# A change to a kernel

A Trainium2 kernel in Tile for eight cores. Each change is traced through the code before it is run; then its result is given, and at the end why.

## The inputs

From the reference program:

~~~python
kernel_name = 'mk_decoder_postln_d1_seqx_r2_f0848a'
~~~

The reference program's inputs, by name, type and shape, before any split over the cores:

~~~text
x: bfloat16 [16, 256, 2048]
ctx_4096: bfloat16 [16, 256, 2048]
L0_attn_bv_q: bfloat16 [4, 512]
L0_attn_bv_k: bfloat16 [4, 512]
L0_attn_bv_v: bfloat16 [4, 512]
L0_xattn_Wq: bfloat16 [512, 256]
L0_xattn_Wk: bfloat16 [512, 256]
L0_xattn_Wv: bfloat16 [512, 256]
L0_xattn_Wo: bfloat16 [256, 512]
L0_xattn_bo: bfloat16 [256]
L0_xattn_g: bfloat16 [1, 256, 1]
L0_ffn_router_w: bfloat16 [4, 2048]
L0_ffn_A: bfloat16 [4, 16, 2048]
L0_ffn_B: bfloat16 [4, 2048, 16]
~~~

## The kernel

This version passes the check below. Parts that the changes do not touch are left out, as marked.

~~~python
import random
from concourse import mybir, bass
from concourse.masks import make_identity
from concourse.libnrt import PhysicalAddress, get_dma_mask_from_physical, logical_to_physical_core_id
BF = mybir.dt.bfloat16
F32 = mybir.dt.float32
A = mybir.AluOpType
AF = mybir.ActivationFunctionType
AX = mybir.AxisListType
ET = mybir.EngineType
NB = 2
T = 256
D = 2048
H = 4
EPS = 1e-5
BANKS = 8
def input_shard_spec():
    c8 = ("core_a", "core_b", "hbm")
    return {"x": (c8, None, None), "ctx_4096": (c8, None, None)}
def _phys(logical):
    return logical_to_physical_core_id(logical, 0, trn_type="TRN2")
class Obj:
    def __init__(self, plan, name, alloc=None, slot=None, t=None):
        self.name, self.alloc, self.t = name, alloc, t
        self.writer, self.readers, self.touch = {}, {}, set()
        self.base = set()
        self.psum = False
        if slot is not None:
            prev = plan.slots.get(slot)
            if prev is not None:
                self.prev = prev
                self.base = prev.touch
            plan.slots[slot] = self
class Plan:
    def __init__(self):
        self.ops, self.slots = [], {}
    def op(self, forms, r=(), w=(), alloc=(), after=(), lat=0.0):
        i = len(self.ops)
        deps = set(after)
        def norm(x):
            return x if isinstance(x, tuple) else (x, None)
        for x in r:
            o, p = norm(x)
            for k in (list(o.writer) if p is None else [p, None]):
                if k in o.writer:
                    deps.add(o.writer[k])
            deps |= o.base
            o.readers.setdefault(p, set()).add(i)
            o.touch.add(i)
        for x in w:
            o, p = norm(x)
            deps |= o.base
            for k in (set(o.writer) | set(o.readers) if p is None else {p, None}):
                if k in o.writer:
                    deps.add(o.writer[k])
                deps |= o.readers.get(k, set())
            if p is None:
                o.writer, o.readers = {None: i}, {}
            else:
                o.writer[p] = i
                o.readers[p] = set()
            o.touch.add(i)
        deps.discard(i)
        self.ops.append(dict(i=i, forms=forms, deps=deps, alloc=list(alloc), lat=lat, objs=[norm(x)[0] for x in list(r) + list(w)]))
        return i
# ... lines 66 to 99 left out
        def arm(i):
            est[i] = []
            for f in ops[i]["forms"]:
                rt = 0.0
                for d in ops[i]["deps"]:
                    t = done[d] + (0.12 if eng_of[d] == f[0] else 0.2)
                    if t > rt:
                        rt = t
                est[i].append((rt, f))
# ... lines 109 to 166 left out
        return dict(finish=max(done), order=order, start=start, done=done, eng=eng_of, where=where)
# ... lines 168 to 214 left out
        self.finish = best["finish"]
        return best["order"]
def kernel(tc, ins, outs):
    nc = tc.nc
    V, S, G, PE, SP = nc.vector, nc.scalar, nc.gpsimd, nc.tensor, nc.sync
    x, ctx, out = ins["x"], ins["ctx_4096"], outs[0]
    rsd = [nc.dram_tensor(f"rsd{k}", [8, 1024], BF) for k in range(2)]
    rx = [nc.dram_tensor(f"rx{k}", [7, 128, D], BF) for k in range(4)]
    with (
        tc.tile_pool(name="const", bufs=1) as cp,
        tc.tile_pool(name="main", bufs=1) as up,
        tc.tile_pool(name="psum", bufs=1, space=bass.MemoryType.PSUM) as pp,
        tc.collective(replica_groups=[list(range(8))], shared_outs=[r[:] for r in rx], sems=4) as cc,
    ):
        plan = Plan()
        op = plan.op
        def sb(name, shape, dtype=BF, slot=None):
            tag = slot or name
            return Obj(plan, name, lambda: up.tile(list(shape), dtype, name=name, tag=tag, bufs=1), slot)
        def ps(name, n=512, dtype=F32):
            o = Obj(plan, name)
            o.psum = True
            o.alloc = lambda: pp.tile([128, n], dtype, name=name, tag=f"bank{o.bank}", bufs=1)
            return o
        def psb(name):
            return ps(name, 1024, BF)
        def have(t, name):
            return Obj(plan, name, t=t)
        def pe(cost, fn, **k):
            return op([("PE", cost, fn)], **k)
        def dve(cost, fn, **k):
            return op([("DVE", cost, fn)], **k)
        def act(cost, fn, **k):
            return op([("ACT", cost, fn)], **k)
        def pool(cost, fn, **k):
            return op([("POOL", cost, fn)], **k)
        def evac(ca, cd, fn, **k):
            return op([("ACT", ca, lambda: fn(S.copy)), ("DVE", cd, lambda: fn(V.tensor_copy))], **k)
        def load(cost, fn, w):
            return op([("LOAD", cost, fn)], w=w, lat=2.9)
# ... lines 255 to 261 left out
        def v4(o, lo, a):
            return o.t[:, lo:lo + 1024].rearrange("p (a c) -> p a c", a=a)
        def wk_raw(): return v4(raw0, 0, 4)
        def wq_raw(): return v4(raw0, 1024, 4)
        def wo_raw(): return v4(raw0, 2048, 2)
        def wv(): return v4(raw0, 3072, 4)
        def ld_in(o, src, i):
            return lambda: SP.dma_start(out=o.t[:, :, i * 1024:i * 1024 + 1024],
                                        in_=src.rearrange("(a p) d -> p a d", p=128)[:, :, i * 1024:i * 1024 + 1024])
        def ld_bv():
            for i, nm in enumerate(("q", "k", "v")):
                S.dma_start(out=bvr.t[16 * i:16 * i + 16, :],
                            in_=ins[f"L0_attn_bv_{nm}"].rearrange("h (a p) -> (h a) p", p=128))
        def ld_w(dst, nm):
            return lambda: SP.dma_start(out=dst(), in_=ins[nm].rearrange("(a p) c -> p a c", p=128))
        def ld_small():
            with nc.allow_non_contiguous_dma(reason="two 256-element vectors"):
                SP.dma_start(out=bog.t[:, 0, :], in_=ins["L0_xattn_bo"].rearrange("(a p) -> p a", p=128))
                SP.dma_start(out=bog.t[:, 1, :], in_=ins["L0_xattn_g"].rearrange("o (a p) u -> p (o a u)", p=128))
        def ld_a():
            SP.dma_start(out=raw1.t[0:64, 0:D], in_=ins["L0_ffn_A"].rearrange("e r f -> (e r) f"))
            SP.dma_start(out=raw1.t[64:68, 0:D], in_=ins["L0_ffn_router_w"][:, :])
        def ld_b():
            SP.dma_start(out=raw1.t[:, D:D + 1024].rearrange("p (e l r) -> p e l r", e=4, l=16),
                         in_=ins["L0_ffn_B"].rearrange("e (p l) r -> p e l r", l=16))
# ... lines 287 to 306 left out
        ident = cp.tile([128, 128], BF, name="ident")
        ones = cp.tile([128, 128], BF, name="ones")
        mask = cp.tile([128, 384], BF, name="mask")
        blk = cp.tile([128, 2], BF, name="blk")
        mhalf = cp.tile([128, 1], F32, name="mhalf")
        ind = cp.tile([128, 8, 128], BF, name="ind")
        rsb = [cp.tile([128, 4, 32], BF, name=f"rsb{i}") for i in range(2)]
        tri = cp.tile([128, 4, 4], F32, name="tri")
        def constants():
# ... lines 316 to 330 left out
            e1 = cp.tile([128, 16], BF, name="e1")
            V.tensor_add(e1[:], ident[:, 0:16], ident[:, 32:48])
            e2 = cp.tile([128, 16], BF, name="e2")
# ... lines 334 to 339 left out
        def warmup():
            for i in range(36):
                PE.matmul(warm.t[:], lhsT=ones[:], rhs=ones[:], start=True, stop=True)
# ... lines 343 to 350 left out
        def f_bsg():
            V.tensor_scalar(bsg.t[:], bvT.t[:], 0.0, 2.0, A.is_ge, A.mult)
            V.tensor_scalar(bsg.t[:], bsg.t[:], -1.0, None, A.add)
            V.tensor_mul(wsg.t[:], bsg.t[:, 0:16], bsg.t[:, 16:32])
        dve(0.5, f_bsg, r=[bvT], w=[bsg, wsg])
        pe(0.06, lambda: PE.matmul(tal.t[:], lhsT=ones[:], rhs=babs.t[:], start=True, stop=True), r=[babs], w=[tal], alloc=[tal])
        def f_al():
            V.reduce_sum(alpha.t[:], tal.t[:].rearrange("p (g a) -> p g a", a=4), axis=AX.X)
            V.scalar_tensor_tensor(ch.t[:], alpha.t[:, 0:4], 2.0 * (512 ** -0.5) / (512.0 * 512.0), alpha.t[:, 4:8], A.mult, A.mult)
            V.tensor_scalar(av.t[:], alpha.t[:, 8:12], 0.5 / 512.0, None, A.mult)
        dve(0.5, f_al, r=[tal], w=[alpha, ch, av])
        def f_sgn():
            V.tensor_scalar(sgn.t[:], sgn.t[:], 0.0, 2.0, A.is_ge, A.mult)
            V.tensor_scalar(sgn.t[:], sgn.t[:], -1.0, None, A.add)
        dve(1.3, f_sgn, r=[sgn], w=[sgn])
        wkT = sb("wkT", (128, 2, 512)); wqT = sb("wqT", (128, 2, 512)); woT = sb("woT", (128, 4, 256))
        def wtr(name, dst, srcs, part):
            p = psb(name)
            def tr():
                for i, s_ in enumerate(srcs()):
                    PE.transpose(p.t[:, i * 128:i * 128 + 128], s_, ident[:])
            pe(0.54, tr, r=[(raw0, part)], w=[p], alloc=[p])
            evac(0.95, 0.62, lambda cpy: cpy(dst.t[:].rearrange("p a b -> p (a b)"), p.t[:]), r=[p], w=[dst])
        pT = sb("pT", (128, 2, 8, 256))
        def load_wk():
            wtr("t_wk", wkT, lambda: [wk_raw()[:, o, c * 128:c * 128 + 128] for c in range(2) for o in range(4)], "wk")
        def load_wq():
            wtr("t_wq", wqT, lambda: [wq_raw()[:, o, c * 128:c * 128 + 128] for c in range(2) for o in range(4)], "wq")
        def load_p():
            wtr("t_wo", woT, lambda: [wo_raw()[:, o, a * 128:a * 128 + 128] for a in range(4) for o in range(2)], "wo")
            for hp in range(4):
                q2 = [ps(f"pp{hp}{i}") for i in range(2)]
                def mm(hp=hp, q2=q2):
                    for ct in range(2):
                        for i in range(2):
                            PE.matmul(q2[i].t[:, ct * 256:ct * 256 + 256], lhsT=wv()[64 * i:64 * i + 64, hp, ct * 128:ct * 128 + 128],
                                      rhs=woT.t[64 * i:64 * i + 64, hp, :], start=True, stop=True, tile_position=(64 * i, 0))
                pe(0.4, mm, r=[(raw0, "wv"), woT], w=q2, alloc=q2)
                for i in range(2):
                    evac(0.5, 0.65, lambda cpy, hp=hp, i=i, q2=q2: cpy(pT.t[:, :, 2 * hp + i, :], q2[i].t[:].rearrange("p (c o) -> p c o", c=2)),
                         r=[q2[i]], w=[(pT, 2 * hp + i)])
        aT = sb("aT", (128, 16, 68)); bT = sb("bT", (64, D))
        def b_lm(): return raw1.t[:, D + 1024:2 * D].rearrange("p (l e r) -> p l e r", l=16, e=4)
        def load_ffn():
            for half in range(2):
                p = psb(f"t_a{half}")
                def tr(half=half, p=p):
                    for i in range(8):
                        f = half * 8 + i
                        PE.transpose(p.t[:, i * 68:(i + 1) * 68], raw1.t[0:68, f * 128:f * 128 + 128], ident[0:68, 0:68])
                pe(0.4, tr, r=[(raw1, "a")], w=[p], alloc=[p])
                evac(0.55, 0.38, lambda cpy, half=half, p=p: cpy(aT.t[:, half * 8:half * 8 + 8, :].rearrange("p a b -> p (a b)"), p.t[:, 0:544]),
                     r=[p], w=[(aT, half)])
            pool(1.0, lambda: G.tensor_copy(b_lm().rearrange("p l e r -> p e l r"), raw1.t[:, D:D + 1024].rearrange("p (e l r) -> p e l r", e=4, l=16)),
                 r=[(raw1, "b")], w=[(raw1, "lm")])
            for half in range(2):
                p = psb(f"t_b{half}")
                def tr(half=half, p=p):
                    for i in range(8):
                        PE.transpose(p.t[0:64, i * 128:i * 128 + 128], b_lm()[:, half * 8 + i].rearrange("p e r -> p (e r)"), ident[:])
                pe(0.54, tr, r=[(raw1, "lm")], w=[p], alloc=[p])
                dve(1.15, lambda half=half, p=p: V.tensor_copy(bT.t[:].rearrange("k (p l) -> k l p", l=16)[:, half * 8:half * 8 + 8, :],
                                                               p.t[0:64, :].rearrange("k (l p) -> k l p", p=128)),
                    r=[p], w=[(bT, half)])
        bo = sb("bo", (128, 2), F32); g16 = sb("g16", (128, 2), F32)
        def f_bog():
            V.tensor_copy(bo.t[:], bog.t[:, 0, :])
            V.tensor_scalar(g16.t[:], bog.t[:, 1, :], 16.0, None, A.mult)
        dve(0.2, f_bog, r=[bog], w=[bo, g16])
        junk = sb("junk", (128, 512))
        class Norm:
            def __init__(self, name, pre, key):
                self.name, self.pre, self.key = name, pre, key
                self.sums = sb(name + "_s", (128, 4), F32)
                self.ssq = sb(name + "_q", (128, 4), F32)
            def square(self, i):
                act(0.58, lambda: S.activation(junk.t[:], self.pre()[:, i * 512:i * 512 + 512], AF.Square, accum_out=self.ssq.t[:, i:i + 1]),
                    r=[self.key(i)], w=[(self.ssq, i), (junk, self.name + str(i))])
            def finish(self, extra_w=()):
                st = sb(self.name + "_st", (128, 5), F32)
                scr = sb(self.name + "_scr", (128, 8), F32)
                def a():
                    V.tensor_scalar(scr.t[:, 0:4], self.sums.t[:], -1.0 / D, 0.0, A.mult, A.add, accum_out=st.t[:, 0:1])
                    V.tensor_scalar(st.t[:, 1:2], st.t[:, 0:1], -1.0, None, A.mult)
                dve(0.3, a, r=[self.sums], w=[(scr, 0), (st, 0)])
                def b():
                    V.tensor_scalar(scr.t[:, 4:8], self.ssq.t[:], 1.0 / D, 0.0, A.mult, A.add, accum_out=st.t[:, 2:3])
                    V.scalar_tensor_tensor(st.t[:, 3:4], st.t[:, 0:1], st.t[:, 1:2], st.t[:, 2:3], A.mult, A.add)
                    V.tensor_scalar(st.t[:, 3:4], st.t[:, 3:4], 0.0, EPS, A.max, A.add)
                dve(0.55, b, r=[self.ssq, (st, 0)], w=[(scr, 1), (st, 1)])
                pool(0.55, lambda: G.tensor_tensor(st.t[:, 4:5], st.t[:, 3:4], mhalf[:, 0:1], A.pow), r=[(st, 1)], w=[(st, 2)])
                for i in range(2):
                    def ap(e, i=i):
                        sl = self.pre()[:, i * 1024:i * 1024 + 1024]
                        e.tensor_scalar(sl, sl, st.t[:, 0:1], st.t[:, 4:5], A.add, A.mult)
                    ks = [self.key(2 * i), self.key(2 * i + 1)]
                    op([("DVE", 0.46, lambda ap=ap: ap(V)), ("POOL", 1.25, lambda ap=ap: ap(G))], r=ks + [(st, 0), (st, 2)], w=ks)
        tanhs = []
        def attn(b):
            xb = xs[b]
            xT = sb(f"xT{b}", (128, 16, 256), slot="xT")
            xw = sb(f"xw{b}", (128, 16, 256), slot="xw")
            v = sb(f"v{b}", (128, 2, D), slot="v")
            at = sb(f"at{b}", (128, 4, 384), slot="at")
            for g in range(4):
                p = psb(f"t_x{b}{g}")
                def tr(g=g, p=p):
                    for i in range(4):
                        for tt in range(2):
                            PE.transpose(p.t[:, (i * 2 + tt) * 128:(i * 2 + tt) * 128 + 128],
                                         xb.t[:, tt, (g * 4 + i) * 128:(g * 4 + i) * 128 + 128], ident[:])
                pe(0.54, tr, r=[(xb, g // 2)], w=[p], alloc=[p])
                evac(0.95, 0.62, lambda cpy, g=g, p=p: cpy(xT.t[:, g * 4:g * 4 + 4, :].rearrange("p a b -> p (a b)"), p.t[:]), r=[p], w=[(xT, g)])
                def sg(g=g):
                    for i in range(4):
                        db = g * 4 + i
                        V.tensor_scalar(xw.t[:, db, :], xT.t[:, db, :], wsg.t[:, db:db + 1], None, A.mult)
                dve(0.8, sg, r=[(xT, g), wsg], w=[(xw, g)])
            for tt in range(2):
                for hf in range(2):
                    def vm(e, tt=tt, hf=hf):
                        sl = slice(hf * 1024, hf * 1024 + 1024)
                        e.tensor_tensor(v.t[:, tt, sl], xb.t[:, tt, sl], sgn.t[:, sl], A.mult)
                    op([("DVE", 0.6, lambda vm=vm: vm(V)), ("POOL", 2.15, lambda vm=vm: vm(G))], r=[(xb, hf), sgn], w=[(v, (tt, hf))])
            for h in range(H):
                sc = ps(f"sc{b}{h}", 384)
                def mm(h=h, sc=sc):
                    for st in range(2):
                        for k in range(4):
                            db = h * 4 + k
                            PE.matmul(sc.t[:, 256 * st:256 * st + (256 if st == 0 else 128)],
                                      lhsT=xw.t[:, db, st * 128:st * 128 + 128], rhs=xT.t[:, db, st * 128:256],
                                      start=(k == 0), stop=(k == 3))
                pe(0.82, mm, r=[(xT, h), (xw, h)], w=[sc], alloc=[sc])
                th = sb(f"th{b}{h}", (128, 384), slot=f"th{h % 2}")
                def tanh(h=h, sc=sc, th=th):
                    S.activation(th.t[:], sc.t[:], AF.Tanh, scale=ch.t[:, h:h + 1])
                tanhs.append(act(0.45, tanh, r=[sc, ch], w=[th]))
                dve(0.48, lambda h=h, th=th: V.scalar_tensor_tensor(at.t[:, h, :], th.t[:], 1.0, mask[:], A.add, A.mult), r=[th], w=[(at, h)])
            x1 = sb(f"x1_{b}", (128, 2, D))
            for tt in range(2):
                ln = Norm(f"ln1_{b}{tt}", lambda tt=tt: x1.t[:, tt], lambda i, tt=tt: (x1, (tt, i)))
                for h in range(H):
                    p = ps(f"av{b}{tt}{h}")
                    def mm(tt=tt, h=h, p=p):
                        for st in range(tt + 1):
                            c0 = 0 if tt == 0 else (128 if st == 0 else 256)
                            PE.matmul(p.t[:], lhsT=at.t[:, h, c0:c0 + 128], rhs=v.t[:, st, h * 512:h * 512 + 512], start=(st == 0), stop=(st == tt))
                    pe(0.27 * (tt + 1), mm, r=[(at, h)] + [(v, (st, h // 2)) for st in range(tt + 1)], w=[p], alloc=[p])
                    def ad(tt=tt, h=h, p=p, ln=ln):
                        sl = slice(h * 512, h * 512 + 512)
                        V.scalar_tensor_tensor(x1.t[:, tt, sl], p.t[:], av.t[:, h:h + 1], xb.t[:, tt, sl], A.mult, A.add,
                                               accum_out=ln.sums.t[:, h:h + 1])
                    dve(0.66, ad, r=[p, av, (xb, h // 2)], w=[(x1, (tt, h)), (ln.sums, h)])
                    ln.square(h)
                ln.finish()
            return x1
        def ctx_path(b):
            c = cs[b]
            cT = sb(f"cT{b}", (128, 16, 256), slot="cT")
            ek = [sb(f"ek{b}{i}", (128, 8, 512), slot=f"ek{i}") for i in range(2)]
            gacc = [ps(f"gacc{b}{i}") for i in range(2)]
            for g in range(4):
                p = psb(f"t_c{b}{g}")
                def tr(g=g, p=p):
                    for i in range(4):
                        for ct in range(2):
                            PE.transpose(p.t[:, (i * 2 + ct) * 128:(i * 2 + ct) * 128 + 128],
                                         c.t[:, ct, (g * 4 + i) * 128:(g * 4 + i) * 128 + 128], ident[:])
                pe(0.54, tr, r=[(c, g // 2)], w=[p], alloc=[p])
                evac(0.95, 0.62, lambda cpy, g=g, p=p: cpy(cT.t[:, g * 4:g * 4 + 4, :].rearrange("p a b -> p (a b)"), p.t[:]), r=[p], w=[(cT, g)])
                for i in range(4):
                    nt = g * 4 + i
                    p = ps(f"k{b}{nt}")
                    def mm(nt=nt, p=p):
                        for ct in range(2):
                            PE.matmul(p.t[:], lhsT=c.t[:, ct, nt * 128:nt * 128 + 128], rhs=wkT.t[:, ct, :], start=(ct == 0), stop=(ct == 1))
                    pe(0.54, mm, r=[(c, g // 2), wkT], w=[p], alloc=[p])
                    act(0.48, lambda nt=nt, p=p: S.activation(ek[nt // 8].t[:, nt % 8, :], p.t[:], AF.Exp), r=[p], w=[(ek[nt // 8], nt)])
                    def gm(nt=nt):
                        for ct in range(2):
                            PE.matmul(gacc[ct].t[:], lhsT=cT.t[:, nt, ct * 128:ct * 128 + 128], rhs=ek[nt // 8].t[:, nt % 8, :],
                                      start=(nt == 0), stop=(nt == 15))
                    pe(0.54, gm, r=[(cT, g), (ek[nt // 8], nt)], w=gacc, alloc=gacc if nt == 0 else ())
            zp = ps(f"z{b}", 4)
            def z():
                for ot in range(4):
                    for nt in range(16):
                        PE.matmul(zp.t[:, ot:ot + 1], lhsT=ek[nt // 8].t[:, nt % 8, ot * 128:ot * 128 + 128],
                                  rhs=ones[:, 0:1], start=(nt == 0), stop=(nt == 15))
            pe(1.7, z, r=ek, w=[zp], alloc=[zp])
            rz = sb(f"rz{b}", (128, 4), F32)
            dve(0.1, lambda: V.reciprocal(rz.t[:], zp.t[:]), r=[zp], w=[rz])
            gT = sb(f"gT{b}", (128, 2, 512), slot="gT")
            for ct in range(2):
                evac(0.5, 0.63, lambda cpy, ct=ct: cpy(gT.t[:, ct, :], gacc[ct].t[:]), r=[gacc[ct]], w=[(gT, ct)])
            mT = sb(f"mT{b}", (128, 4, 256))
            for ot in range(4):
                mp = ps(f"m{b}{ot}", 256)
                def mm(ot=ot, mp=mp):
                    for i in range(2):
                        h = 2 * ot + i
                        for ct in range(2):
                            PE.matmul(mp.t[64 * i:64 * i + 64, :], lhsT=gT.t[:, ct, h * 64:h * 64 + 64], rhs=pT.t[:, ct, h, :],
                                      start=(ct == 0), stop=(ct == 1), tile_position=(0, 64 * i))
                pe(0.35, mm, r=[gT, (pT, 2 * ot), (pT, 2 * ot + 1)], w=[mp], alloc=[mp])
                dve(0.4, lambda ot=ot, mp=mp: V.tensor_scalar(mT.t[:, ot, :], mp.t[:], rz.t[:, ot:ot + 1], 0.125, A.mult, A.mult), r=[mp, rz], w=[(mT, ot)])
            return mT
        def q_path(b, x1):
            sl = ("eqA", "eqB") if b == 0 else ("xT", "xw")
            eq = [sb(f"eq{b}{i}", (128, 2, D), slot=sl[i]) for i in range(2)]
            stp = ps(f"st{b}", 128)
            def stv(): return stp.t[:].rearrange("p (m h n) -> p m h n", m=2, h=8)
            for np_ in range(2):
                for i in range(2):
                    c = np_ * 2 + i
                    for ot in range(4):
                        p = ps(f"q{b}{c}{ot}")
                        def mm(c=c, ot=ot, p=p):
                            for ct in range(2):
                                PE.matmul(p.t[:], lhsT=wqT.t[:, ct, ot * 128:ot * 128 + 128], rhs=x1.t[:, ct, c * 512:c * 512 + 512],
                                          start=(ct == 0), stop=(ct == 1))
                        pe(0.54, mm, r=[wqT, (x1, (0, c)), (x1, (1, c))], w=[p], alloc=[p])
                        act(0.48, lambda c=c, ot=ot, p=p: S.activation(eq[ot // 2].t[:, ot % 2, c * 512:c * 512 + 512], p.t[:], AF.Exp),
                            r=[p], w=[(eq[ot // 2], (ot, 2 * c)), (eq[ot // 2], (ot, 2 * c + 1))])
                    def st(np_=np_, i=i):
                        for n2 in range(4):
                            nt = i * 4 + n2
                            n0 = np_ * 1024 + nt * 128
                            for ot in range(4):
                                PE.matmul(stv()[:, np_, 2 * ot:2 * ot + 2, nt], lhsT=eq[ot // 2].t[:, ot % 2, n0:n0 + 128], rhs=blk[:], start=True, stop=True)
                    pe(0.48, st, r=[(eq[ot // 2], (ot, 2 * c + u)) for ot in range(4) for u in range(2)], w=[(stp, c)],
                       alloc=[stp] if c == 0 else ())
                tr_ = psb(f"t_rs{b}{np_}")
                if b == 1:
                    r = have(rsb[np_], f"rsb{np_}")
                    def rc(np_=np_, r=r):
                        with nc.allow_low_precision(reason="softmax reciprocals as a bf16 matmul operand"):
                            V.reciprocal(r.t[:, :, 0:16].rearrange("p j (h i) -> p j h i", i=2),
                                         stp.t[:, np_ * 64:np_ * 64 + 64].rearrange("p (h j i) -> p j h i", h=8, j=4))
                    dve(0.48, rc, r=[(stp, 2 * np_), (stp, 2 * np_ + 1)], w=[r])
                    pe(0.1, lambda r=r, p=tr_: PE.transpose(p.t[:, 0:128], r.t[:].rearrange("p j k -> p (j k)"), ident[:]), r=[r], w=[tr_], alloc=[tr_])
                    rT = sb(f"rT{b}{np_}", (128, 128))
                    dve(0.14, lambda rT=rT, p=tr_: V.tensor_copy(rT.t[:], p.t[:, 0:128]), r=[tr_], w=[rT])
                    for j in range(4):
                        for otp in range(2):
                            rb = ps(f"rb{b}{np_}{otp}{j}")
                            def mm(otp=otp, j=j, rb=rb, rT=rT):
                                for o2 in range(2):
                                    for i in range(2):
                                        c0 = o2 * 256 + i * 128
                                        PE.matmul(rb.t[:, c0:c0 + 128], lhsT=ind[32 * j:32 * j + 32, (otp * 2 + o2) * 2 + i, :],
                                                  rhs=rT.t[32 * j:32 * j + 32, :], start=True, stop=True, tile_position=(32 * j, 0))
                            pe(0.31, mm, r=[rT], w=[rb], alloc=[rb])
                            def ml(np_=np_, otp=otp, j=j, rb=rb):
                                n0 = np_ * 1024 + j * 256
                                e = eq[otp].t[:, :, n0:n0 + 256]
                                V.tensor_mul(e, e, rb.t[:].rearrange("p (o n) -> p o n", o=2))
# ... lines 609 to 612 left out
                def rc(np_=np_, rs=rs):
                    with nc.allow_low_precision(reason="softmax reciprocals as a bf16 factor"):
                        V.reciprocal(rs.t[:], stp.t[:, np_ * 64:np_ * 64 + 64])
                dve(0.48, rc, r=[(stp, 2 * np_), (stp, 2 * np_ + 1)], w=[rs])
                pe(0.1, lambda rs=rs, p=tr_: PE.transpose(p.t[0:64, 0:128], rs.t[:], ident[:]), r=[rs], w=[tr_], alloc=[tr_])
                rT = sb(f"rT{b}{np_}", (64, 128))
                dve(0.14, lambda rT=rT, p=tr_: V.tensor_copy(rT.t[:], p.t[0:64, 0:128]), r=[tr_], w=[rT])
                rb = sb(f"rb{b}{np_}", (128, 4, 1024), slot="rb")
                d = rsd[np_]
                def wr(d=d, rT=rT):
                    SP.dma_start(out=d[:, :].rearrange("h (n p) -> (h n) p", p=128), in_=rT.t[:])
                def rd(d=d, rb=rb):
                    for h2 in range(2):
                        SP.dma_start(out=rb.t[64 * h2:64 * h2 + 64],
                                     in_=d[:, :].rearrange("(o t) n -> t o n", t=2)[h2].partition_broadcast(64))
# ... lines 628 to 630 left out
                for otp in range(2):
                    def ml(np_=np_, otp=otp, rb=rb):
                        e = eq[otp].t[:, :, np_ * 1024:np_ * 1024 + 1024]
                        V.tensor_mul(e, e, rb.t[:, 2 * otp:2 * otp + 2, :])
                    ks = [(eq[otp], (otp * 2 + o2, np_ * 4 + j)) for o2 in range(2) for j in range(4)]
                    dve(1.15, ml, r=[rb] + ks, w=ks)
            return eq
        def xout(b, x1, qn, mT):
            t = sb(f"t{b}", (128, 2, D), slot=f"xin{b}")
            sq = sb(f"sq{b}", (128, 2, D), slot=f"cin{b}")
            ln = [Norm(f"ln2_{b}{o}", lambda o=o: t.t[:, o], lambda i, o=o: (t, (o, i))) for o in range(2)]
            for c in range(4):
                sl = slice(c * 512, c * 512 + 512)
                for o in range(2):
                    p = ps(f"o{b}{c}{o}")
                    def mm(o=o, p=p, sl=sl):
                        for ot in range(4):
                            PE.matmul(p.t[:], lhsT=mT.t[:, ot, o * 128:o * 128 + 128], rhs=qn[ot // 2].t[:, ot % 2, sl],
                                      start=(ot == 0), stop=(ot == 3))
                    pe(1.07, mm, r=[mT] + [(qn[ot // 2], (ot, 2 * c + u)) for ot in range(4) for u in range(2)], w=[p], alloc=[p])
                    op([("ACT", 0.57, lambda o=o, p=p, sl=sl: S.activation(t.t[:, o, sl], p.t[:], AF.Identity, bias=bo.t[:, o:o + 1])),
                        ("DVE", 0.66, lambda o=o, p=p, sl=sl: V.tensor_scalar(t.t[:, o, sl], p.t[:], bo.t[:, o:o + 1], None, A.add))],
                       r=[p, bo], w=[(t, (o, c))])
                def f_sq(e, sl=sl):
                    e.tensor_tensor(sq.t[:, :, sl], t.t[:, :, sl], t.t[:, :, sl], A.mult)
                ks = [(t, (o, c)) for o in range(2)]
                op([("DVE", 0.6, lambda f=f_sq: f(V)), ("POOL", 2.2, lambda f=f_sq: f(G))], r=ks, w=[(sq, c)])
                ss = ps(f"ss{b}{c}")
                def mm(sl=sl, ss=ss):
                    for ct in range(2):
                        PE.matmul(ss.t[:], lhsT=ones[:], rhs=sq.t[:, ct, sl], start=(ct == 0), stop=(ct == 1))
                pe(0.54, mm, r=[(sq, c)], w=[ss], alloc=[ss])
                lg = sb(f"lnss{b}{c}", (128, 512), F32, slot=f"lnss{c % 2}")
                rbc = sb(f"rbc{b}{c}", (128, 512), slot=f"rbc{c % 2}")
                def f_ln(lg=lg, ss=ss):
                    S.activation(lg.t[:], ss.t[:], AF.Ln)
                act(0.5, f_ln, r=[ss], w=[lg], after=[table])
                act(0.5, lambda lg=lg, rbc=rbc: S.activation(rbc.t[:], lg.t[:], AF.Exp, scale=-0.5), r=[lg], w=[rbc])
                def tm(sl=sl, rbc=rbc):
                    V.tensor_scalar(rbc.t[:], rbc.t[:], 1e12, None, A.min)
                    V.tensor_mul(t.t[:, :, sl], t.t[:, :, sl], rbc.t[:].unsqueeze(1).to_broadcast([128, 2, 512]))
                dve(0.95, tm, r=[rbc] + ks, w=[rbc] + ks)
                for o in range(2):
                    def ad(o=o, c=c, sl=sl):
                        V.scalar_tensor_tensor(t.t[:, o, sl], t.t[:, o, sl], g16.t[:, o:o + 1], x1.t[:, o, sl], A.mult, A.add,
                                               accum_out=ln[o].sums.t[:, c:c + 1])
                    dve(0.66, ad, r=[(t, (o, c)), g16, (x1, (o, c))], w=[(t, (o, c)), (ln[o].sums, c)])
                    ln[o].square(c)
            for o in range(2):
                ln[o].finish()
            return t
        sends, stored = [], []
        def ffn(b, x2, tt):
            k = b * 2 + tt
            x2T = sb(f"x2T{k}", (128, 16, 128), slot=f"x2T{k % 2}")
            for g in range(2):
                p = psb(f"t_x2{k}{g}")
                def tr(g=g, p=p):
                    for i in range(8):
                        f = g * 8 + i
                        PE.transpose(p.t[:, i * 128:i * 128 + 128], x2.t[:, tt, f * 128:f * 128 + 128], ident[:])
                pe(0.54, tr, r=[(x2, (tt, 2 * g)), (x2, (tt, 2 * g + 1))], w=[p], alloc=[p])
                evac(0.95, 0.62, lambda cpy, g=g, p=p: cpy(x2T.t[:, g * 8:g * 8 + 8, :].rearrange("p a b -> p (a b)"), p.t[:]), r=[p], w=[(x2T, g)])
            mp = ps(f"mid{k}", 68)
            def mm():
                for f in range(16):
                    PE.matmul(mp.t[:], lhsT=x2T.t[:, f, :], rhs=aT.t[:, f, :], start=(f == 0), stop=(f == 15))
            pe(0.7, mm, r=[x2T, aT], w=[mp], alloc=[mp])
            nmx = sb(f"nmx{k}", (128, 1), F32); ex = sb(f"ex{k}", (128, 4), F32); lgs = sb(f"lgs{k}", (128, 4), F32)
            gt = sb(f"gt{k}", (128, 4, 4), F32); eqt = sb(f"eqt{k}", (128, 4, 4), F32); rank = sb(f"rank{k}", (128, 4), F32)
            se = sb(f"se{k}", (128, 1), F32); gm = sb(f"gm{k}", (128, 4, 16)); rse = sb(f"rse{k}", (128, 2), F32); gmT = sb(f"gmT{k}", (64, 128))
            dve(0.12, lambda: V.tensor_reduce(nmx.t[:], mp.t[:, 64:68], axis=AX.X, op=A.max, negate=True), r=[mp], w=[nmx])
            act(0.2, lambda: S.activation(ex.t[:], mp.t[:, 64:68], AF.Exp, bias=nmx.t[:]), r=[mp, nmx], w=[ex])
            def rk():
                V.tensor_copy(lgs.t[:], mp.t[:, 64:68])
                lj = lgs.t[:].unsqueeze(1).to_broadcast([128, 4, 4])
                le = lgs.t[:].unsqueeze(2).to_broadcast([128, 4, 4])
                V.tensor_tensor(gt.t[:], lj, le, A.is_gt)
                V.tensor_tensor(eqt.t[:], lj, le, A.is_equal)
                V.tensor_mul(eqt.t[:], eqt.t[:], tri[:])
                V.tensor_add(gt.t[:], gt.t[:], eqt.t[:])
                V.reduce_sum(rank.t[:], gt.t[:], axis=AX.X)
            dve(1.1, rk, r=[mp], w=[lgs, gt, eqt, rank])
            def gmf():
                V.scalar_tensor_tensor(ex.t[:], rank.t[:], 2.0, ex.t[:], A.is_lt, A.mult, accum_out=se.t[:])
                V.tensor_tensor(gm.t[:], mp.t[:, 0:64].rearrange("p (e r) -> p e r", r=16), ex.t[:].unsqueeze(2).to_broadcast([128, 4, 16]), A.mult)
            dve(0.4, gmf, r=[rank, ex, mp], w=[ex, se, gm])
            tg = psb(f"t_gm{k}")
            pe(0.1, lambda: PE.transpose(tg.t[0:64, 0:128], gm.t[:].rearrange("p e r -> p (e r)"), ident[:]), r=[gm], w=[tg], alloc=[tg])
            dve(0.14, lambda: V.tensor_copy(gmT.t[:], tg.t[0:64, 0:128]), r=[tg], w=[gmT])
            def rs():
                V.tensor_scalar(rse.t[:, 0:1], se.t[:], 0.25, None, A.mult)
                V.reciprocal(rse.t[:, 1:2], rse.t[:, 0:1])
            dve(0.25, rs, r=[se], w=[rse])
            y = sb(f"y{k}", (128, D), slot=f"y{k % 3}")
            ln = Norm(f"ln3_{k}", lambda: y.t[:], lambda i: (y, i))
            for i in range(4):
                p = ps(f"d{k}{i}")
                sl = slice(i * 512, i * 512 + 512)
                pe(0.31, lambda p=p, sl=sl: PE.matmul(p.t[:], lhsT=gmT.t[:], rhs=bT.t[:, sl], start=True, stop=True), r=[gmT, bT], w=[p], alloc=[p])
                dve(0.66, lambda p=p, sl=sl, i=i: V.scalar_tensor_tensor(y.t[:, sl], p.t[:], rse.t[:, 1:2], x2.t[:, tt, sl], A.mult, A.add,
                                                                         accum_out=ln.sums.t[:, i:i + 1]),
                    r=[p, rse, (x2, (tt, i))], w=[(y, i), (ln.sums, i)])
                ln.square(i)
            ln.finish()
            sent = Obj(plan, f"sent{k}")
            op([("OUT", 5.4, lambda: send(b, tt, y.t))], r=[y], w=[sent], lat=5.2)
            op([("OUT", 12.7, lambda: store(b, tt, y.t))], r=[y, sent], after=list(stored), lat=2.5)
            stored[:] = [len(plan.ops) - 1]
        def send(b, tt, y):
            k = b * 2 + tt
            first_send = not sends
            sends.append(k)
            for arm in tc.SwitchCoreId([ET.Pool], n=128):
                r = arm.logical % 8
                chip = arm.logical - r
                p0 = _phys(chip)
                if r == 0:
                    if first_send:
                        cc.wait_entry_barrier(synchronizes=[q[:] for q in rx])
                    n = sum(bin(get_dma_mask_from_physical(_phys(chip + j), p0)).count("1") for j in range(1, 8))
                    cc.wait_inc(cc.sems[k], n, acquire=[rx[k][:]])
                else:
                    pa = PhysicalAddress.from_phys(p0)
                    cc.remote_dma(rx[k][r - 1], y[:], remote_sem=cc.sems[k], pid=pa.pnc, routing_id=pa.rid,
                                  dma_engine_mask=get_dma_mask_from_physical(arm.pa.phys, p0))
        def store(b, tt, y):
            k = b * 2 + tt
            for arm in tc.SwitchCoreId([ET.SP], n=128):
                if arm.logical % 8 == 0:
                    SP.dma_start(out=out[b, tt * 128:tt * 128 + 128, :], in_=y[:])
                    SP.dma_start(out=out.rearrange("(r b) t n -> r b t n", b=2)[1:8, b, tt * 128:tt * 128 + 128, :], in_=rx[k][:])
        x1a = attn(0)
        load_wk()
        load_wq()
        load_p()
        x1b = attn(1)
        table = act(1.3, lambda: S.preload_act_table_set("natural_log_exp_and_others"), after=list(tanhs))
        load_ffn()
        m = [ctx_path(0), None]
        q0 = q_path(0, x1a)
        x2a = xout(0, x1a, q0, m[0])
        for tt in range(2):
            ffn(0, x2a, tt)
        m[1] = ctx_path(1)
        q1 = q_path(1, x1b)
        x2b = xout(1, x1b, q1, m[1])
        for tt in range(2):
            ffn(1, x2b, tt)
        order = plan.schedule()
        print("PLAN", plan.finish)
        constants()
        n_ld = len(loads)
        with tc.manual_schedule(engines={ET.PE, ET.Activation, ET.DVE, ET.Pool}):
            for i, f in order:
                o = plan.ops[i]
                for ob in o["objs"]:
                    if ob.t is None and ob.alloc is not None:
                        ob.t = ob.alloc()
                f[2]()
~~~

## The check

Each version is built for the chip and then run in the instruction-level simulator with its race detector on. The run must end, and the outputs must be finite and agree with the reference within bounds. A version can fail by a data race, a semaphore race, a deadlock, NaN or inf, wrong values, a read of memory that it has not written, or a refusal by the build. The simulator fills memory that was never written with NaN and refuses most reads of bytes that still belong to an earlier tile. Tile gives a tile its slot at its first write; tiles of one tag take their slots in the order in which the code first writes them, while other ready work may be reordered; a deadlock over slots is found when the kernel is built.

## Change 1, to the kernel above

~~~diff
--- before.py
+++ after.py
@@ -389,6 +389,7 @@
                 for i in range(2):
                     evac(0.5, 0.65, lambda cpy, hp=hp, i=i, q2=q2: cpy(pT.t[:, :, 2 * hp + i, :], q2[i].t[:].rearrange("p (c o) -> p c o", c=2)),
                          r=[q2[i]], w=[(pT, 2 * hp + i)])
+        asum = sb("asum", (128, 68), F32)
         aT = sb("aT", (128, 16, 68)); bT = sb("bT", (64, D))
         def b_lm(): return raw1.t[:, D + 1024:2 * D].rearrange("p (l e r) -> p l e r", l=16, e=4)
         def load_ffn():
@@ -401,6 +402,12 @@
                 pe(0.4, tr, r=[(raw1, "a")], w=[p], alloc=[p])
                 evac(0.55, 0.38, lambda cpy, half=half, p=p: cpy(aT.t[:, half * 8:half * 8 + 8, :].rearrange("p a b -> p (a b)"), p.t[:, 0:544]),
                      r=[p], w=[(aT, half)])
+            ap = ps("asum", 68)
+            def asm():
+                for f in range(16):
+                    PE.matmul(ap.t[:], lhsT=ones[:], rhs=aT.t[:, f, :], start=(f == 0), stop=(f == 15))
+            pe(0.7, asm, r=[aT], w=[ap], alloc=[ap])
+            dve(0.15, lambda: V.tensor_copy(asum.t[:], ap.t[:]), r=[ap], w=[asum])
             pool(1.0, lambda: G.tensor_copy(b_lm().rearrange("p l e r -> p e l r"), raw1.t[:, D:D + 1024].rearrange("p (e l r) -> p e l r", e=4, l=16)),
                  r=[(raw1, "b")], w=[(raw1, "lm")])
             for half in range(2):
@@ -426,9 +433,10 @@
             def square(self, i):
                 act(0.58, lambda: S.activation(junk.t[:], self.pre()[:, i * 512:i * 512 + 512], AF.Square, accum_out=self.ssq.t[:, i:i + 1]),
                     r=[self.key(i)], w=[(self.ssq, i), (junk, self.name + str(i))])
-            def finish(self, extra_w=()):
-                st = sb(self.name + "_st", (128, 5), F32)
+            def stats(self, eps=None):
+                self.st = sb(self.name + "_st", (128, 5), F32)
                 scr = sb(self.name + "_scr", (128, 8), F32)
+                st = self.st
                 def a():
                     V.tensor_scalar(scr.t[:, 0:4], self.sums.t[:], -1.0 / D, 0.0, A.mult, A.add, accum_out=st.t[:, 0:1])
                     V.tensor_scalar(st.t[:, 1:2], st.t[:, 0:1], -1.0, None, A.mult)
@@ -436,9 +444,15 @@
                 def b():
                     V.tensor_scalar(scr.t[:, 4:8], self.ssq.t[:], 1.0 / D, 0.0, A.mult, A.add, accum_out=st.t[:, 2:3])
                     V.scalar_tensor_tensor(st.t[:, 3:4], st.t[:, 0:1], st.t[:, 1:2], st.t[:, 2:3], A.mult, A.add)
-                    V.tensor_scalar(st.t[:, 3:4], st.t[:, 3:4], 0.0, EPS, A.max, A.add)
-                dve(0.55, b, r=[self.ssq, (st, 0)], w=[(scr, 1), (st, 1)])
+                    V.tensor_scalar(st.t[:, 3:4], st.t[:, 3:4], 0.0, EPS if eps is None else eps.t[:], A.max, A.add)
+                dve(0.55, b, r=[self.ssq, (st, 0)] + ([] if eps is None else [eps]), w=[(scr, 1), (st, 1)])
                 pool(0.55, lambda: G.tensor_tensor(st.t[:, 4:5], st.t[:, 3:4], mhalf[:, 0:1], A.pow), r=[(st, 1)], w=[(st, 2)])
+            def eps_below(self):
+                e = sb(self.name + "_e", (128, 1), F32)
+                pool(0.15, lambda: G.tensor_scalar(e.t[:], self.st.t[:, 3:4], EPS, None, A.mult), r=[(self.st, 1)], w=[e])
+                return e
+            def apply(self):
+                st = self.st
                 for i in range(2):
                     def ap(e, i=i):
                         sl = self.pre()[:, i * 1024:i * 1024 + 1024]
@@ -488,6 +502,7 @@
                 tanhs.append(act(0.45, tanh, r=[sc, ch], w=[th]))
                 dve(0.48, lambda h=h, th=th: V.scalar_tensor_tensor(at.t[:, h, :], th.t[:], 1.0, mask[:], A.add, A.mult), r=[th], w=[(at, h)])
             x1 = sb(f"x1_{b}", (128, 2, D))
+            lns = []
             for tt in range(2):
                 ln = Norm(f"ln1_{b}{tt}", lambda tt=tt: x1.t[:, tt], lambda i, tt=tt: (x1, (tt, i)))
                 for h in range(H):
@@ -503,8 +518,30 @@
                                                accum_out=ln.sums.t[:, h:h + 1])
                     dve(0.66, ad, r=[p, av, (xb, h // 2)], w=[(x1, (tt, h)), (ln.sums, h)])
                     ln.square(h)
-                ln.finish()
-            return x1
+                ln.stats()
+                lns.append(ln)
+            wq = sb(f"wq{b}", (128, 2, 512), slot="wq")
+            nm = sb(f"nm{b}", (128, 2))
+            gs = sb(f"gs{b}", (128, 2), F32)
+            qb = sb(f"qb{b}", (128, 4), F32)
+            for tt in range(2):
+                st = lns[tt].st
+                op([("DVE", 0.26, lambda tt=tt, st=st: V.tensor_scalar(wq.t[:, tt, :], wqT.t[:, tt, :], st.t[:, 4:5], None, A.mult)),
+                    ("POOL", 0.7, lambda tt=tt, st=st: G.tensor_scalar(wq.t[:, tt, :], wqT.t[:, tt, :], st.t[:, 4:5], None, A.mult))],
+                   r=[(st, 2), wqT], w=[(wq, tt)])
+                pool(0.15, lambda tt=tt, st=st: G.tensor_copy(nm.t[:, tt:tt + 1], st.t[:, 0:1]), r=[(st, 0)], w=[(nm, tt)])
+                def f_gs(tt=tt, st=st):
+                    G.tensor_tensor(gs.t[:, tt:tt + 1], st.t[:, 3:4], st.t[:, 4:5], A.mult)
+                    G.tensor_tensor(gs.t[:, tt:tt + 1], gs.t[:, tt:tt + 1], g16.t[:, tt:tt + 1], A.mult)
+                pool(0.3, f_gs, r=[(st, 1), (st, 2), g16], w=[(gs, tt)])
+            qp = ps(f"qb{b}", 4)
+            def mm():
+                for ot in range(4):
+                    for ct in range(2):
+                        PE.matmul(qp.t[:, ot:ot + 1], lhsT=wq.t[:, ct, ot * 128:ot * 128 + 128], rhs=nm.t[:, ct:ct + 1], start=(ct == 0), stop=(ct == 1))
+            pe(0.25, mm, r=[wq, nm], w=[qp], alloc=[qp])
+            dve(0.1, lambda: V.tensor_copy(qb.t[:], qp.t[:]), r=[qp], w=[qb])
+            return x1, wq, qb, gs, [ln.eps_below() for ln in lns]
         def ctx_path(b):
             c = cs[b]
             cT = sb(f"cT{b}", (128, 16, 256), slot="cT")
@@ -556,7 +593,8 @@
                 pe(0.35, mm, r=[gT, (pT, 2 * ot), (pT, 2 * ot + 1)], w=[mp], alloc=[mp])
                 dve(0.4, lambda ot=ot, mp=mp: V.tensor_scalar(mT.t[:, ot, :], mp.t[:], rz.t[:, ot:ot + 1], 0.125, A.mult, A.mult), r=[mp, rz], w=[(mT, ot)])
             return mT
-        def q_path(b, x1):
+        def q_path(b, att):
+            x1, wq, qb = att[:3]
             sl = ("eqA", "eqB") if b == 0 else ("xT", "xw")
             eq = [sb(f"eq{b}{i}", (128, 2, D), slot=sl[i]) for i in range(2)]
             stp = ps(f"st{b}", 128)
@@ -568,11 +606,11 @@
                         p = ps(f"q{b}{c}{ot}")
                         def mm(c=c, ot=ot, p=p):
                             for ct in range(2):
-                                PE.matmul(p.t[:], lhsT=wqT.t[:, ct, ot * 128:ot * 128 + 128], rhs=x1.t[:, ct, c * 512:c * 512 + 512],
+                                PE.matmul(p.t[:], lhsT=wq.t[:, ct, ot * 128:ot * 128 + 128], rhs=x1.t[:, ct, c * 512:c * 512 + 512],
                                           start=(ct == 0), stop=(ct == 1))
-                        pe(0.54, mm, r=[wqT, (x1, (0, c)), (x1, (1, c))], w=[p], alloc=[p])
-                        act(0.48, lambda c=c, ot=ot, p=p: S.activation(eq[ot // 2].t[:, ot % 2, c * 512:c * 512 + 512], p.t[:], AF.Exp),
-                            r=[p], w=[(eq[ot // 2], (ot, 2 * c)), (eq[ot // 2], (ot, 2 * c + 1))])
+                        pe(0.54, mm, r=[wq, (x1, (0, c)), (x1, (1, c))], w=[p], alloc=[p])
+                        act(0.48, lambda c=c, ot=ot, p=p: S.activation(eq[ot // 2].t[:, ot % 2, c * 512:c * 512 + 512], p.t[:], AF.Exp, bias=qb.t[:, ot:ot + 1]),
+                            r=[p, qb], w=[(eq[ot // 2], (ot, 2 * c)), (eq[ot // 2], (ot, 2 * c + 1))])
                     def st(np_=np_, i=i):
                         for n2 in range(4):
                             nt = i * 4 + n2
@@ -635,7 +673,8 @@
                     ks = [(eq[otp], (otp * 2 + o2, np_ * 4 + j)) for o2 in range(2) for j in range(4)]
                     dve(1.15, ml, r=[rb] + ks, w=ks)
             return eq
-        def xout(b, x1, qn, mT):
+        def xout(b, att, qn, mT):
+            x1, gs, e1 = att[0], att[3], att[4]
             t = sb(f"t{b}", (128, 2, D), slot=f"xin{b}")
             sq = sb(f"sq{b}", (128, 2, D), slot=f"cin{b}")
             ln = [Norm(f"ln2_{b}{o}", lambda o=o: t.t[:, o], lambda i, o=o: (t, (o, i))) for o in range(2)]
@@ -672,15 +711,16 @@
                 dve(0.95, tm, r=[rbc] + ks, w=[rbc] + ks)
                 for o in range(2):
                     def ad(o=o, c=c, sl=sl):
-                        V.scalar_tensor_tensor(t.t[:, o, sl], t.t[:, o, sl], g16.t[:, o:o + 1], x1.t[:, o, sl], A.mult, A.add,
+                        V.scalar_tensor_tensor(t.t[:, o, sl], t.t[:, o, sl], gs.t[:, o:o + 1], x1.t[:, o, sl], A.mult, A.add,
                                                accum_out=ln[o].sums.t[:, c:c + 1])
-                    dve(0.66, ad, r=[(t, (o, c)), g16, (x1, (o, c))], w=[(t, (o, c)), (ln[o].sums, c)])
+                    dve(0.66, ad, r=[(t, (o, c)), (gs, o), (x1, (o, c))], w=[(t, (o, c)), (ln[o].sums, c)])
                     ln[o].square(c)
             for o in range(2):
-                ln[o].finish()
-            return t
+                ln[o].stats(e1[o])
+            return t, ln
         sends, stored = [], []
-        def ffn(b, x2, tt):
+        def ffn(b, x2ln, tt):
+            x2, l2 = x2ln[0], x2ln[1][tt]
             k = b * 2 + tt
             x2T = sb(f"x2T{k}", (128, 16, 128), slot=f"x2T{k % 2}")
             for g in range(2):
@@ -696,25 +736,30 @@
                 for f in range(16):
                     PE.matmul(mp.t[:], lhsT=x2T.t[:, f, :], rhs=aT.t[:, f, :], start=(f == 0), stop=(f == 15))
             pe(0.7, mm, r=[x2T, aT], w=[mp], alloc=[mp])
-            nmx = sb(f"nmx{k}", (128, 1), F32); ex = sb(f"ex{k}", (128, 4), F32); lgs = sb(f"lgs{k}", (128, 4), F32)
+            nmx = sb(f"nmx{k}", (128, 1), F32); ex = sb(f"ex{k}", (128, 4), F32);
             gt = sb(f"gt{k}", (128, 4, 4), F32); eqt = sb(f"eqt{k}", (128, 4, 4), F32); rank = sb(f"rank{k}", (128, 4), F32)
             se = sb(f"se{k}", (128, 1), F32); gm = sb(f"gm{k}", (128, 4, 16)); rse = sb(f"rse{k}", (128, 2), F32); gmT = sb(f"gmT{k}", (64, 128))
-            dve(0.12, lambda: V.tensor_reduce(nmx.t[:], mp.t[:, 64:68], axis=AX.X, op=A.max, negate=True), r=[mp], w=[nmx])
-            act(0.2, lambda: S.activation(ex.t[:], mp.t[:, 64:68], AF.Exp, bias=nmx.t[:]), r=[mp, nmx], w=[ex])
+            md = sb(f"md{k}", (128, 68), F32)
+            st2 = l2.st
+            dve(0.16, lambda: V.scalar_tensor_tensor(md.t[:], asum.t[:], st2.t[:, 0:1], mp.t[:], A.mult, A.add), r=[asum, (st2, 0), mp], w=[md])
+            def f_nmx():
+                V.tensor_reduce(nmx.t[:], md.t[:, 64:68], axis=AX.X, op=A.max, negate=True)
+                V.tensor_mul(nmx.t[:], nmx.t[:], st2.t[:, 4:5])
+            dve(0.25, f_nmx, r=[md, (st2, 2)], w=[nmx])
+            act(0.2, lambda: S.activation(ex.t[:], md.t[:, 64:68], AF.Exp, bias=nmx.t[:], scale=st2.t[:, 4:5]), r=[md, nmx, (st2, 2)], w=[ex])
             def rk():
-                V.tensor_copy(lgs.t[:], mp.t[:, 64:68])
-                lj = lgs.t[:].unsqueeze(1).to_broadcast([128, 4, 4])
-                le = lgs.t[:].unsqueeze(2).to_broadcast([128, 4, 4])
+                lj = md.t[:, 64:68].unsqueeze(1).to_broadcast([128, 4, 4])
+                le = md.t[:, 64:68].unsqueeze(2).to_broadcast([128, 4, 4])
                 V.tensor_tensor(gt.t[:], lj, le, A.is_gt)
                 V.tensor_tensor(eqt.t[:], lj, le, A.is_equal)
                 V.tensor_mul(eqt.t[:], eqt.t[:], tri[:])
                 V.tensor_add(gt.t[:], gt.t[:], eqt.t[:])
                 V.reduce_sum(rank.t[:], gt.t[:], axis=AX.X)
-            dve(1.1, rk, r=[mp], w=[lgs, gt, eqt, rank])
+            dve(0.95, rk, r=[md], w=[gt, eqt, rank])
             def gmf():
                 V.scalar_tensor_tensor(ex.t[:], rank.t[:], 2.0, ex.t[:], A.is_lt, A.mult, accum_out=se.t[:])
-                V.tensor_tensor(gm.t[:], mp.t[:, 0:64].rearrange("p (e r) -> p e r", r=16), ex.t[:].unsqueeze(2).to_broadcast([128, 4, 16]), A.mult)
-            dve(0.4, gmf, r=[rank, ex, mp], w=[ex, se, gm])
+                V.tensor_tensor(gm.t[:], md.t[:, 0:64].rearrange("p (e r) -> p e r", r=16), ex.t[:].unsqueeze(2).to_broadcast([128, 4, 16]), A.mult)
+            dve(0.4, gmf, r=[rank, ex, md], w=[ex, se, gm])
             tg = psb(f"t_gm{k}")
             pe(0.1, lambda: PE.transpose(tg.t[0:64, 0:128], gm.t[:].rearrange("p e r -> p (e r)"), ident[:]), r=[gm], w=[tg], alloc=[tg])
             dve(0.14, lambda: V.tensor_copy(gmT.t[:], tg.t[0:64, 0:128]), r=[tg], w=[gmT])
@@ -732,7 +777,8 @@
                                                                          accum_out=ln.sums.t[:, i:i + 1]),
                     r=[p, rse, (x2, (tt, i))], w=[(y, i), (ln.sums, i)])
                 ln.square(i)
-            ln.finish()
+            ln.stats(l2.eps_below())
+            ln.apply()
             sent = Obj(plan, f"sent{k}")
             op([("OUT", 5.4, lambda: send(b, tt, y.t))], r=[y], w=[sent], lat=5.2)
             op([("OUT", 12.7, lambda: store(b, tt, y.t))], r=[y, sent], after=list(stored), lat=2.5)
~~~

### Trace

**Step 1. The hunks in order.**
- Load block: new SBUF `asum` [128,68] F32, new PSUM `ap` [128,68] filled by 16 matmuls of `ones` against `aT`, then a Vector copy.
- `Norm`: `finish` splits into `stats(eps)`, `eps_below` and `apply`; EPS may become a [128,1] pointer scalar; `eps_below` adds a Pool op.
- `attn`: `finish` becomes `stats` only. New tiles are `wq{b}` (tag "wq", one slot), `nm`, `gs`, `qb`; PSUM `qb{b}` is [128,4]. `attn` reads `wqT` and `g16` and returns five items.
- `q_path`: `wqT` becomes `wq`; Exp takes `bias=qb`.
- `xout`: `g16` becomes `gs`; `stats(e1[o])`, no apply.
- `ffn`: `md` replaces `mp` and `lgs`; the nmx scale is new; `ln.stats(...)` is followed by `ln.apply()`.
- The closing calls are unchanged: `attn(0)`, `load_wk()`, `load_wq()`, `load_p()`, `attn(1)`.

**Step 2. The `asum` matmuls.**
`ap` has 68 fp32 columns, 272 bytes, inside one 2 KiB bank. f=0 has start, f=15 has stop, and all 16 write the same range. Both halves of `aT` are written by the evacuations recorded just above, and `r=[aT]` with part None gathers both part writers. `load_ffn()` is recorded before any `ffn` call, so `asum` has its writer before its readers. Since `ones` is all ones by name (its fill is in the omitted constants), every partition holds the column sum.

**Step 3. Norm operands.**
`V.tensor_scalar(st[:,3:4], st[:,3:4], 0.0, eps.t[:], A.max, A.add)` mixes an immediate with a [128,1] F32 pointer; the Trainium skill's page on VectorE allows a [P,1] scalar operand. `eps_below` runs on Pool over SBUF only, so the ban on PSUM there is not touched. Key (st,1) is written by `b` before `eps_below` reads it. `ffn` calls `ln.stats` then `ln.apply`, and `self.st` is set by the first. No fault here.

**Step 4. The algebra.**
With s = sqrt(var1+EPS), `gs` = st3·st4·g16 = s·g16, so t = s·(g16·a + xhat) + mean. The next norm removes the mean, and its eps must be EPS·s², which is `EPS * st[3]`. The same holds one level down: `md` = mp − mean·asum, with the Exp scaled by st4 and nmx by st4. The rank is unchanged under a positive row scale. Query: `wq` = wqT·rstd per token row, `nm` = −mean, `qb` = Σ wq·nm, added as the Exp bias per output row. The signs agree; wrong values do not follow from the formulae.

**Step 5. Who writes `wqT` before `attn` reads it?**
The new lines are `V.tensor_scalar(wq.t[:, tt, :], wqT.t[:, tt, :], st.t[:, 4:5], None, A.mult)` and its Pool form, with `r=[(st, 2), wqT]`. The write is in `load_wq()`: `wtr("t_wq", wqT, ...)`, whose evacuation has `w=[dst]`. The order of calls is `x1a = attn(0)`, then `load_wk()`, then `load_wq()`.

Run `Plan.op` for b=0, tt=0. `wqT` becomes (wqT, None); the loop is over `list(o.writer)`, and `o.writer` is `{}`. No dependency is added. `o.base` is empty because `wqT` has no slot. `o.readers` becomes {None: {i}}. For tt=1 the same happens, with a second reader.

**Step 6. Could the planner still put the write first?**
When the evacuation in `load_wq` is recorded, part None loops over `set(o.writer) | set(o.readers)` = {None}, and `deps |= o.readers.get(k, set())` adds both scaling ops. The write is therefore made to follow the two reads. The body of `schedule` is partly left out, but any order that respects `deps` emits the two scalings first. The emission loop allocates `wqT` at its first toucher through `ob.alloc()`, then calls `f[2]()`, which reads the tile with nothing written to it. Tile derives its dependencies from that issue order, so it sees a write after a read, not the wanted read after write.

The old code was safe because `wqT` was read only in `q_path`, called after `load_wq()`. For b=1 the writer exists, since `attn(1)` comes after it. So the b=0 read is of bytes never written, on every schedule.

**Step 7. `g16` in the same place.**
`f_bog` is recorded in the kernel body beneath `bo = sb(...)`, ahead of all `attn` calls, and writes `g16`. `f_gs` thus has its writer. This question closes.

**Step 8. The one slot "wq".**
`wq1` gets `base = prev.touch` of `wq0`. A record takes `deps |= o.base` at recording time. When `attn(1)` records its scalings, `wq0.touch` holds two scalings and the `qp` matmul; the 16 matmul groups of `q_path(0)` are recorded later. Nothing in the plan makes `wq1`'s write follow them. If the planner places it before them, Tile holds that write until `wq0` is released by matmuls later in the order. Those matmuls feed Exps and further Vector work, and the blocked in-order engine may stand in their way, as a slot deadlock. Conversely, a later `q_path(0)` read has no edge from the `wq1` writer either. Whether this occurs depends on the omitted scheduler; it is possible, not certain.

**Step 9. Remaining places.**
`qp` uses four one-column groups, each finished before the next begins, so a later start clearing the bank's written-bits overwrites no open sum; the Trainium skill's PSUM page says that only bits, not data, are cleared. `nm` is bf16 like `wq`, a legal matmul pair. `md` is SBUF, so `gm` no longer reads PSUM. The `gs` read uses key (gs, o), written per tt. `lgs` has no remaining reader.

**Step 10. Forecast.**
The certain fault is the read of `wqT` in `attn(0)` before `load_wq` writes it, fixed in that order by the plan's own write-after-read edges. The slot order of `wq` ranks second, as schedule-dependent. The expected first failure is a read of never-written memory; a slot deadlock at build is the main rival.

Verdict before the run: it reads memory that it has not written, or goes out of bounds (chance of passing: 3 in 100).

### Result

The version read memory that it had not written, or went out of bounds.

~~~text
concourse.bass_interp.WorkerFailure: Worker process crashed during simulation: 1 (exit code 1), 2 (exit code 1), 3 (exit code 1), 4 (exit code 1), 5 (exit code 1), 6 (exit code 1), 7 (exit code 1), 8 (exit code 1)
Worker 1 raised RuntimeError: Attempt to read data for sbuf tensor wqT_544 (id: 59) accessed memory that's uninitialized
(The other workers' errors are in this exception's `raised`, and on stderr.)
~~~

## Trying a fix

Steps 5 and 6 found it: `wqT_544` is the `wqT` that `attn(0)` scales before `load_wq()` writes it. Moving the scaling and bias sum into `q_path` restores that order; it also records `wq1` after every `wq0` reader, closing step 8's slot gap without another tile.

~~~diff
--- before.py
+++ after.py
@@ -521,13 +521,8 @@
                 ln.stats()
                 lns.append(ln)
-            wq = sb(f"wq{b}", (128, 2, 512), slot="wq")
             nm = sb(f"nm{b}", (128, 2))
             gs = sb(f"gs{b}", (128, 2), F32)
-            qb = sb(f"qb{b}", (128, 4), F32)
             for tt in range(2):
                 st = lns[tt].st
-                op([("DVE", 0.26, lambda tt=tt, st=st: V.tensor_scalar(wq.t[:, tt, :], wqT.t[:, tt, :], st.t[:, 4:5], None, A.mult)),
-                    ("POOL", 0.7, lambda tt=tt, st=st: G.tensor_scalar(wq.t[:, tt, :], wqT.t[:, tt, :], st.t[:, 4:5], None, A.mult))],
-                   r=[(st, 2), wqT], w=[(wq, tt)])
                 pool(0.15, lambda tt=tt, st=st: G.tensor_copy(nm.t[:, tt:tt + 1], st.t[:, 0:1]), r=[(st, 0)], w=[(nm, tt)])
                 def f_gs(tt=tt, st=st):
@@ -535,12 +530,5 @@
                     G.tensor_tensor(gs.t[:, tt:tt + 1], gs.t[:, tt:tt + 1], g16.t[:, tt:tt + 1], A.mult)
                 pool(0.3, f_gs, r=[(st, 1), (st, 2), g16], w=[(gs, tt)])
-            qp = ps(f"qb{b}", 4)
-            def mm():
-                for ot in range(4):
-                    for ct in range(2):
-                        PE.matmul(qp.t[:, ot:ot + 1], lhsT=wq.t[:, ct, ot * 128:ot * 128 + 128], rhs=nm.t[:, ct:ct + 1], start=(ct == 0), stop=(ct == 1))
-            pe(0.25, mm, r=[wq, nm], w=[qp], alloc=[qp])
-            dve(0.1, lambda: V.tensor_copy(qb.t[:], qp.t[:]), r=[qp], w=[qb])
-            return x1, wq, qb, gs, [ln.eps_below() for ln in lns]
+            return x1, lns, nm, gs, [ln.eps_below() for ln in lns]
         def ctx_path(b):
             c = cs[b]
@@ -595,5 +583,19 @@
             return mT
         def q_path(b, att):
-            x1, wq, qb = att[:3]
+            x1, lns, nm = att[:3]
+            wq = sb(f"wq{b}", (128, 2, 512), slot="wq")
+            qb = sb(f"qb{b}", (128, 4), F32)
+            for tt in range(2):
+                ls = lns[tt].st
+                op([("DVE", 0.26, lambda tt=tt, ls=ls: V.tensor_scalar(wq.t[:, tt, :], wqT.t[:, tt, :], ls.t[:, 4:5], None, A.mult)),
+                    ("POOL", 0.7, lambda tt=tt, ls=ls: G.tensor_scalar(wq.t[:, tt, :], wqT.t[:, tt, :], ls.t[:, 4:5], None, A.mult))],
+                   r=[(ls, 2), wqT], w=[(wq, tt)])
+            qp = ps(f"qb{b}", 4)
+            def qmm():
+                for ot in range(4):
+                    for ct in range(2):
+                        PE.matmul(qp.t[:, ot:ot + 1], lhsT=wq.t[:, ct, ot * 128:ot * 128 + 128], rhs=nm.t[:, ct:ct + 1], start=(ct == 0), stop=(ct == 1))
+            pe(0.25, qmm, r=[wq, nm], w=[qp], alloc=[qp])
+            dve(0.1, lambda: V.tensor_copy(qb.t[:], qp.t[:]), r=[qp], w=[qb])
             sl = ("eqA", "eqB") if b == 0 else ("xT", "xw")
             eq = [sb(f"eq{b}{i}", (128, 2, D), slot=sl[i]) for i in range(2)]
~~~

Both `q_path` calls follow `load_wq()`, so the scalings gain an edge from the `wqT` evacuation. When `q_path(1)` is recorded, `wq0.touch` already holds its two scalings, the bias sum and 16 matmul groups. No SBUF tile is added. The planner's left-out order and bank choice may shift, and an error in values hidden by the crash could appear; the algebra in step 4 makes that less likely. Chance of passing: 84 in 100.

The patched version passed the check.

By the order of the calls, `wqT` has its writer when the patched version records the scalings. That version, which was not run on a chip, no longer reads unwritten bytes of `wqT` in the simulator. The patch cures the fault. It gives up only the early place of `wq` and `qb` in the record. Calling `load_wq()` before `attn(0)` would supply the `wqT` edge too, but not the slot's. No run tested the slot's order alone.

## Why change 1 failed

The rule is in `Plan.op`: a read takes an edge from a writer of its tensor only if that writer is already recorded, through `if k in o.writer`. A writer recorded later is instead ordered behind that read. The original kernel read `wqT` only in `q_path`, called after `load_wq()`; that order protected it. Which of the two scalings read first, and on Vector or Pool, is not printed.

A chip would be harmed by the code's own order (not run): the scalings would take whatever bytes lay in SBUF as weights, and `wq0`, hence the queries of batch 0, would be wrong.

The trace in hindsight. The forecast was right. Steps 5 and 6 decided it: an empty `o.writer` at the first read, then a write-after-read edge that fixes the wrong order on every schedule.

Step 8's rival, a slot deadlock on "wq", did not occur: such a deadlock is found when the kernel is built, and the message comes from the simulation, so the build had found none. Where the omitted `schedule` placed the `wq1` writes is not printed. The gap in the plan's edges is real in the failing version. The patched version closes it: `q_path(1, x1b)` is recorded after `q_path(0, x1a)`, so `wq0.touch` already holds those matmuls when `wq1` is first recorded.

Step 2's value of `ones` rests on the omitted `constants`. The passing run is consistent with steps 3, 4, 7 and 9 in the simulator, because their lines stand in it, some moved into `q_path`.

To carry over. When a change moves the use of a tensor into an earlier recorded function, and the planner gives a read an edge from a writer of its tensor only if that writer is already recorded, check that the writer's call comes before the new reader's; if not, the planner orders the write after the read.
